# A change to a kernel

A Trainium2 kernel in raw Bass. Each change is traced through the code before it is run; then its result is given, and at the end why.

## The inputs

From the reference program:

~~~python
kernel_name = 'mk_xattn_ffn_d2_seqx_r8_992da3'
~~~

The reference program's inputs, by name, type and shape:

~~~text
x: float32 [128, 64, 128]
ctx_1024: float32 [128, 64, 128]
itok_BxS2_0_2047: int32 [128, 64]
mask_SxS2_bk1: bool [64, 64]
mask_BxS2_bf0: bool [128, 64]
L0_xattn_Wq: float32 [128, 128]
L0_xattn_bq: float32 [128]
L0_xattn_Wk: float32 [128, 128]
L0_xattn_bk: float32 [128]
L0_xattn_Wv: float32 [128, 128]
L0_xattn_bv: float32 [128]
L0_xattn_Wo: float32 [128, 128]
L0_xattn_bo: float32 [128]
L0_ffn_Wg: float32 [128, 8]
L0_ffn_W1: float32 [8, 128, 512]
L0_ffn_W2: float32 [8, 512, 128]
L1_xattn_Wq: float32 [128, 128]
L1_xattn_bq: float32 [128]
L1_xattn_Wk: float32 [128, 128]
L1_xattn_bk: float32 [128]
L1_xattn_Wv: float32 [128, 128]
L1_xattn_bv: float32 [128]
L1_xattn_Wo: float32 [128, 128]
L1_xattn_bo: float32 [128]
L1_ffn_W_fc: float32 [512, 128]
L1_ffn_W_proj: float32 [128, 512]
~~~

## The kernel

This version passes the check below. Parts that the changes do not touch are left out, as marked.

~~~python
from contextlib import ExitStack
import concourse.bass as bass
from concourse import mybir
ALU = mybir.AluOpType
ACT = mybir.ActivationFunctionType
AX = mybir.AxisListType
F32 = mybir.dt.float32
BF16 = mybir.dt.bfloat16
U8 = mybir.dt.uint8
U32 = mybir.dt.uint32
P = 128
BATCH, SEQ, DIM = 128, 64, 128
HEADS, HEAD = 16, 8
TOKENS = BATCH * SEQ
TILES = 4
CHUNK = TILES * P
CHUNKS = TOKENS // CHUNK
HALVES = 2 * TILES
HH = HEADS // 2
PAIRS = HEADS // 2
VW = 2 * (HEAD + 1)
EXPERTS, FF = 8, 512
FC = FF // P
# ... lines 24 to 29 stand in the diff
    with ctx:
        def sb(name, shape, dt=F32):
            return ctx.enter_context(nc.sbuf_tensor(name, shape, dt))
        def sem(name):
            return ctx.enter_context(nc.semaphore(name))
        bank = [ctx.enter_context(nc.psum_tensor(f"bank{i}", [P, 512], F32)) for i in range(8)]
        x = sb("x", [P, CHUNKS * TILES, DIM])
        ident = sb("ident", [P, P])
# ... lines 38 to 50 stand in the diff
        attn_words = sb("attn_words", [P, SEQ // 4], U32)
        mask_add = sb("mask_add", [P, CHUNKS * TILES, SEQ], BF16)
        stats = sb("stats", [P, TILES, 6])
# ... lines 54 to 58 left out
        rstd = sb("rstd", [P, TILES])
        square = sb("square", [P, TILES])
        x_bias = [sb(f"x_bias{i}", [P, TILES, DIM]) for i in range(2)]
        xhat = sb("xhat", [P, TILES, DIM])
        xT = sb("xT", [P, CHUNK])
# ... lines 64 to 70 stand in the diff
        shifted = [sb(f"shifted{i}", [P, HH, SEQ]) for i in range(2)]
        probsT = [sb(f"probsT{i}", [P, 4, P]) for i in range(2)]
        rsum = sb("rsum", [P, HEADS])
        o_norm = sb("o_norm", [P, DIM])
        oT = sb("oT", [P, P])
        logits = sb("logits", [P, TILES, EXPERTS])
# ... lines 77 to 94 stand in the diff
        s_out = [sem(f"s_out{i}") for i in range(2)]
        s_setup = sem("s_setup")
# ... lines 97 to 101 left out
        for l in range(2):
            for name in ("ctx_in0", "ctx_in1", "ctx_turned", "x_turned", "k_made", "q_made", "v_made", "scores",
# ... lines 104 to 111 stand in the diff
        def tiles_of(t, c):
# ... lines 113 to 118 stand in the diff
                sp.dma_start(dst, src, **how).then_inc(landed[0], 16)
            landed = [s_first]
            const(ident[:, :], d["ident"])
            const(head_mask[:, :], d["head_mask"])
            sp.dma_start(ctx_in[0][:, :, :], ctx_d[:, 0:TILES, :]).then_inc(A[0]["ctx_in0"], 16)
            sp.dma_start(x[:, 0:TILES, :], x_d[:, 0:TILES, :]).then_inc(s_x[0], 16)
# ... lines 125 to 136 left out
            sp.dma_start(ctx_in[1][:, :, :], ctx_d[:, TILES:2 * TILES, :]).then_inc(A[0]["ctx_in1"], 16)
            for b in range(2):
                const(attn_words[64 * b:64 * b + 64, :], d["attn_mask"])
# ... lines 140 to 148 stand in the diff
                for p in range(2):
                    c = 2 * i + p
                    sp.wait_ge(s_x[p], 16 * (i + 1))
# ... lines 152 to 157 stand in the diff
            with sp.Fori(0, CHUNKS // 2 - 1) as i:
                for p in range(2):
                    sp.wait_ge(A[1]["ctx_turned"], 2 * i + p + 1)
                    sp.dma_start(ctx_in[p][:, :, :], chunk_of(ctx_d, 2 * i + p + 2)).then_inc(A[1][f"ctx_in{p}"], 16)
            with sp.Fori(0, CHUNKS // 2) as i:
                for p in range(2):
                    sp.wait_ge(F["out"], 2 * i + p + 1)
# ... lines 165 to 177 stand in the diff
                    dve.memset(v_ext[p][64 * h2:64 * h2 + 64, :, :, h2 * (HEAD + 1) + HEAD], 1.0)
            dve.wait_ge(s_first, N_FIRST)
            dve.tensor_copy(identb[:, :], ident[:, :]).then_inc(s_setup, 1)
            def make_masks():
                dve.wait_ge(s_const, N_CONST)
                am = attn_words[:, :].bitcast(U8).rearrange("p (a k) -> p a k", a=1)
                for c in range(0, CHUNKS * TILES, CHUNKS):
                    part = slice(c, c + CHUNKS)
                    dve.tensor_tensor(mask_add[:, part, :], pad_words[:, part, :].bitcast(U8),
                                      am.broadcast_to([P, CHUNKS, SEQ]), ALU.max)
# ... lines 188 to 193 stand in the diff
            def mean_var(done):
                for j in range(TILES):
                    last = dve.bn_aggr(meanvar[:, j, :], stats[:, j, :])
                last.then_inc(done, 1)
            def attention(l):
# ... lines 199 to 232 left out
                def residual(c, p):
                    dve.wait_ge(s["wo"], c + 1)
# ... lines 235 to 241 stand in the diff
                        if u == 0 and not first:
                            invert_sums(c - 1, 3)
# ... lines 244 to 247 left out
                        dve.drain()
# ... lines 249 to 254 left out
                        if u == 0 and not last:
                            if l == 0:
                                dve.wait_ge(s_x[1 - p], 16 * i)
                            take_stats(c + 1)
                        if u == 1 and not last:
# ... lines 260 to 265 stand in the diff
                    dve.drain()
                    normalise()
                dve.wait_ge(s["bias"], 1)
                dve.tensor_tensor(b_o[l][:, :], b_o[l][:, :], bank[7][:, 0:DIM], ALU.add).then_inc(s["bias"], 1)
                if l == 0:
                    dve.wait_ge(s_x[0], 16)
                take_stats(0)
# ... lines 273 to 296 stand in the diff
                dve.tensor_tensor(above[:, :, :, :], other, own, ALU.is_gt)
# ... lines 298 to 350 stand in the diff
                for t in range(STEPS - 1):
                    dve.scalar_tensor_tensor(out=mem[:, :], in0=neg[t][:, :], scalar=-BETA, in1=y_sb[p][:, :],
# ... lines 353 to 355 left out
                    dve.drain()
# ... lines 357 to 401 left out
        def _(pool):
# ... lines 403 to 405 left out
            def layer_norm(c, s):
                pool.wait_ge(s["stats"], c + 1)
                pool.tensor_tensor(var[:, :], meanvar[:, :, 1], eps[:, :], ALU.add)
                pool.drain()
                pool.tensor_tensor(rstd[:, :], var[:, :], power[:, :], ALU.pow)
                pool.drain()
                pool.tensor_tensor(square[:, :], rstd[:, :], rstd[:, :], ALU.mult)
                pool.drain()
                pool.tensor_tensor(square[:, :], square[:, :], var[:, :], ALU.mult)
                pool.drain()
                pool.tensor_scalar(square[:, :], square[:, :], -0.5, 1.5, ALU.mult, ALU.add)
                pool.drain()
                pool.tensor_tensor(rstd[:, :], rstd[:, :], square[:, :], ALU.mult)
                pool.drain()
                pool.tensor_tensor(square[:, :], meanvar[:, :, 0], rstd[:, :], ALU.mult)
                pool.drain()
# ... lines 422 to 443 stand in the diff
        @block.scalar
        def _(act):
            def copy(dst, src):
                return act.activation(dst, src, ACT.Copy)
            def norm(c, s):
                act.wait_ge(s["rstd"], c + 1)
                for j, t in enumerate(tiles_of(x, c)):
                    last = act.activation(xhat[:, j, :], t, ACT.Identity, scale=rstd[:, j:j + 1],
                                          bias=shift[:, j:j + 1])
                last.then_inc(s["xhat"], 1)
            act.wait_ge(s_first, N_FIRST)
            act.wait_ge(s_setup, 1)
            def attention(l):
# ... lines 457 to 476 left out
                def take_x(c):
                    act.wait_ge(s["x_turned"], c + 1)
                    copy(xT[:, :], bank[5][:, :]).then_inc(s["x_evac"], 1)
# ... lines 480 to 503 left out
                def chunk(c, p, first, last):
# ... lines 505 to 547 left out
            def take_x(c, s):
                act.wait_ge(s["x_turned"], c + 1)
                copy(xT[:, :], bank[4][:, :]).then_inc(s["x_evac"], 1)
# ... lines 551 to 571 stand in the diff
                    relu(hid[p][:, f, :], FC * c + f, F, f)
                for f in range(FC):
                    if f == 0:
                        act.wait_ge(F["relu"], FC * (c + 1))
                    act.activation(hid[p][:, f, :], hid[p][:, f, :], ACT.Square).then_inc(F["square"], 1)
# ... lines 577 to 605 left out
        def _(pe):
            pe.wait_ge(s_first, N_FIRST)
            pe.wait_ge(s_setup, 1)
            def turn(dst, src, done):
                for j in range(TILES):
                    last = pe.transpose(dst[:, j * P:(j + 1) * P], src[:, j, :], ident[:, :])
                last.then_inc(done, 1)
            def attention(l):
# ... lines 614 to 677 left out
                def project_o(c, j, first=False):
# ... lines 679 to 681 left out
                    ins = pe.matmul(bank[7][:, j * P:(j + 1) * P], oT[:, :], wo, start=True, stop=True)
                    if j == TILES - 1:
                        ins.then_inc(s["wo"], 1)
                def chunk(c, i, p, first, last):
# ... lines 686 to 744 left out
                turn_o(CHUNKS - 1, 3, 6)
# ... lines 746 to 792 stand in the diff
                for f in range(FC):
                    if not first:
                        pe.wait_ge(F["relu"], FC * c + f + 1 - FC)
                    pe.matmul(bank[f][:, :], w_fc[:, f * P:(f + 1) * P], xT[:, :],
                              start=True, stop=True).then_inc(F["hidden"], 1)
# ... lines 798 to 800 left out
            def spiking_down(c, p, first):
# ... lines 802 to 804 left out
                for j in range(TILES):
                    for f in range(FC):
                        ins = pe.matmul(bank[6][:, j * P:(j + 1) * P], hid[p][:, f, j * P:(j + 1) * P],
                                        w_proj[:, f, :], start=(f == 0), stop=(f == FC - 1))
                ins.then_inc(F["y"], 1)
            def count(c, p, first):
# ... lines 811 to 813 left out
                for t in range(STEPS):
                    ins = pe.matmul(bank[5][:, :], identb[:, :], spikes[p][:, t, :], start=(t == 0),
# ... lines 816 to 840 left out
def kernel(x, ctx_1024, itok_BxS2_0_2047, mask_SxS2_bk1, mask_BxS2_bf0,
# ... lines 842 to 850 left out
    arrays = {
# ... lines 852 to 858 left out
        "Wg": lay(L0_ffn_Wg), "W1": lay(L0_ffn_W1), "W2": lay(L0_ffn_W2),
# ... lines 860 to 865 stand in the diff
    d = {n: nc.dram_tensor(f"in_{n}", a.shape, mybir.dt.from_np(a.dtype), kind="ExternalInput").ap()
# ... lines 867 to 871 left out
~~~

## The check

Each version is built for the chip and then run in the instruction-level simulator with its race detector on. The run must end, and the outputs must be finite and agree with the reference within bounds. A version can fail by a data race, a semaphore race, a deadlock, NaN or inf, wrong values, a read of memory that it has not written, or a refusal by the build. The simulator fills memory that was never written with NaN and refuses most reads of bytes that still belong to an earlier tile. The race detector takes semaphore waits and drains, with what follows from them, as order. Queue order serves between TensorE's matmuls and transposes, except in the row-tile case below; on another engine it does not order a compute instruction's write after an earlier compute instruction's read, whatever the distance. It also counts as data races, when nothing orders them, two engines on one PSUM bank and 32-partition quadrant, reads included; two matmuls from different row tiles of one tiling mode into one bank and quadrant; and two Pool instructions in which different Q7 cores both read or both write the same 16 partitions, the cores being counted from each operand's start partition. A wait on an engine's compute instruction covers its earlier compute instructions. Most reads of SBUF or PSUM bytes last written under another tensor's name are refused, padding included.

## Change 1, to the kernel above

~~~diff
--- before.py
+++ after.py
@@ -24,6 +24,14 @@
 SCALE = HEAD ** -0.5
 EPS = 1e-5
 MASKED = -3.0e38
+TOP = 2
+ROWS = 256
+HALF_ROWS = ROWS // P
+BLOCKS = (TOP * TOKENS + EXPERTS * (ROWS - 1)) // ROWS
+REGION = TOKENS
+SPARE = EXPERTS * REGION
+UNUSED = SPARE + ROWS
+SCRATCH = UNUSED + EXPERTS * ROWS
 STEPS, BETA, THRESHOLD = 5, 0.9, 1.0
 def program(nc, d):
     ctx = ExitStack()
@@ -38,13 +46,20 @@
         identb = sb("identb", [P, P], BF16)
         head_mask = sb("head_mask", [P, HH])
         lower = sb("lower", [P, EXPERTS, EXPERTS])
+        before = sb("before", [P, P])
+        beforeb = sb("beforeb", [P, P], BF16)
+        onesb = sb("onesb", [P, P], BF16)
+        region = sb("region", [P, EXPERTS])
+        starts = sb("starts", [P, REGION // ROWS])
+        block_no = sb("block_no", [P, 1])
+        tail_rows = sb("tail_rows", [P, HALF_ROWS, EXPERTS])
+        unused = sb("unused", [P, HALF_ROWS, EXPERTS])
         w_attn = [sb(f"w_attn{l}", [P, 4, DIM]) for l in range(2)]
         b_qk = [sb(f"b_qk{l}", [P, 2, 2]) for l in range(2)]
         b_v = [sb(f"b_v{l}", [P, 1]) for l in range(2)]
         b_o = [sb(f"b_o{l}", [P, DIM]) for l in range(2)]
         w_gate = sb("w_gate", [P, EXPERTS])
-        w1 = sb("w1", [P, EXPERTS, FF])
-        w2 = sb("w2", [P, EXPERTS * FC, DIM])
+        w12 = sb("w12", [P, 2, EXPERTS, FF])
         w_fc = sb("w_fc", [P, FF])
         w_proj = sb("w_proj", [P, FC, DIM])
         pad_words = sb("pad_words", [P, CHUNKS * TILES, SEQ // 4], U32)
@@ -64,7 +79,8 @@
         ctx_in = [sb(f"ctx_in{i}", [P, TILES, DIM]) for i in range(2)]
         ctxT = sb("ctxT", [P, CHUNK])
         kT = sb("kT", [P, 2 * TILES, SEQ])
-        k_masked = [sb(f"k_masked{i}", [P, 2 * TILES, HH, SEQ]) for i in range(2)]
+        room = [sb(f"room{i}", [P, 2 * TILES * HH * SEQ]) for i in range(2)]
+        k_masked = [room[i][:, :].rearrange("p (a h k) -> p a h k", a=2 * TILES, h=HH) for i in range(2)]
         q_masked = sb("q_masked", [P, TILES, 2, P])
         v_ext = [sb(f"v_ext{i}", [P, TILES * 2, PAIRS, VW]) for i in range(2)]
         row_max = [sb(f"row_max{i}", [P, HH]) for i in range(2)]
@@ -77,18 +93,59 @@
         above = sb("above", [P, TILES, EXPERTS, EXPERTS])
         equal = sb("equal", [P, TILES, EXPERTS, EXPERTS])
         rank = sb("rank", [P, TILES, EXPERTS])
+        chosen = sb("chosen", [P, TOP, TILES, EXPERTS])
+        selected = sb("selected", [P, TILES, EXPERTS], BF16)
+        seen = sb("seen", [P, EXPERTS], BF16)
+        tile_sum = sb("tile_sum", [P, EXPERTS])
+        place = sb("place", [P, TILES, EXPERTS])
+        picked = sb("picked", [P, TOP, TILES, EXPERTS])
         top = sb("top", [P, TILES])
         gsum = sb("gsum", [P, TILES])
         ssum = sb("ssum", [P, TILES])
         gexp = sb("gexp", [P, TILES, EXPERTS])
-        comb = sb("comb", [P, TILES, EXPERTS])
+        top_exp = sb("top_exp", [P, TOP, TILES])
+        row = sb("row", [P, TOP, TILES])
+        to_row = sb("to_row", [P, TOP, TILES], U32)
+        rows_to = sb("rows_to", [P, TOP, TILES], U32)
+        row_of = sb("row_of", [P, CHUNKS, TOP * TILES])
+        result_row = sb("result_row", [P, CHUNKS, TOP * TILES], U32)
+        moved = sb("moved", [P, EXPERTS])
+        moved_by = sb("moved_by", [P, CHUNKS, TOP * TILES])
+        weight_of = sb("weight_of", [P, CHUNKS, TOP * TILES])
+        counts = sb("counts", [P, EXPERTS])
+        nblocks = sb("nblocks", [P, EXPERTS])
+        started = sb("started", [P, EXPERTS, REGION // ROWS])
+        first_block = sb("first_block", [P, EXPERTS])
+        earlier = sb("earlier", [P, EXPERTS, EXPERTS])
+        within = sb("within", [P, EXPERTS])
+        active = sb("active", [P, EXPERTS])
+        active_in = sb("active_in", [P, EXPERTS])
+        candidate = sb("candidate", [P, EXPERTS])
+        block_info = sb("block_info", [P, 3])
+        block_row = sb("block_row", [1, P], U32)
+        block_expert = sb("block_expert", [1, P], U32)
+        tail = sb("tail", [P, HALF_ROWS, EXPERTS])
+        tail_in = sb("tail_in", [P, HALF_ROWS, EXPERTS])
+        tail_to = sb("tail_to", [P, HALF_ROWS, EXPERTS], U32)
+        zeros = sb("zeros", [P, DIM])
+        x_in = [sb(f"x_in{i}", [P, HALF_ROWS, DIM]) for i in range(2)]
+        x_inT = [sb(f"x_inT{i}", [P, ROWS]) for i in range(2)]
         hid = [sb(f"hid{i}", [P, FC, CHUNK]) for i in range(2)]
-        acc = sb("acc", [P, TILES, DIM])
-        y_sb = [sb(f"y_sb{i}", [P, CHUNK]) for i in range(2)]
-        mem = sb("mem", [P, CHUNK])
-        neg = [sb(f"neg{t}", [P, CHUNK]) for t in range(STEPS)]
-        spikes = [sb(f"spikes{i}", [P, STEPS, CHUNK], BF16) for i in range(2)]
-        result = [sb(f"result{i}", [P, TILES, DIM]) for i in range(2)]
+        w_now = [hid[i][:, 0:2, :] for i in range(2)]
+        hidden_e = [hid[i][:, 2:4, :].rearrange("p a (b t) -> p (a b) t", t=ROWS) for i in range(2)]
+        y_out = [sb(f"y_out{i}", [P, HALF_ROWS, DIM]) for i in range(2)]
+        rows_now = [sb(f"rows_now{i}", [P, TOP * TILES], U32) for i in range(2)]
+        y_in = [sb(f"y_in{i}", [P, TOP * TILES, DIM]) for i in range(2)]
+        n = (STEPS + 1) * CHUNK
+        neg = [room[0][:, t * CHUNK:(t + 1) * CHUNK] for t in range(STEPS)]
+        mem = room[0][:, STEPS * CHUNK:n]
+        y_sb = [room[0][:, n + i * CHUNK:n + (i + 1) * CHUNK] for i in range(2)]
+        n = STEPS * CHUNK // 2
+        spikes = [room[1][:, i * n:(i + 1) * n].bitcast(BF16).rearrange("p (t q) -> p t q", t=STEPS) for i in range(2)]
+        result = [room[1][:, 2 * n + i * CHUNK:2 * n + (i + 1) * CHUNK].rearrange("p (j d) -> p j d", j=TILES)
+                  for i in range(2)]
+        by_expert = nc.dram_tensor("by_expert", (SCRATCH, DIM), F32).ap()
+        results = nc.dram_tensor("results", (BLOCKS * ROWS, DIM), F32).ap()
         s_first = sem("s_first")
         s_const = sem("s_const")
         s_x = [sem(f"s_x{i}") for i in range(2)]
@@ -104,8 +161,11 @@
                          "turned", "pv", "o_turned", "wo", "ctx_evac", "x_evac", "k_evac", "k_ready", "q_ready",
                          "exp", "o_evac", "stats", "rstd", "xhat", "x_bias", "sub", "o_norm", "v_ready", "residual", "bias"):
                 A[l][name] = sem(f"s{l}_{name}")
-        M = {n: sem(f"sm_{n}") for n in ("stats", "rstd", "xhat", "x_turned", "x_evac", "gate", "dist", "gexp", "hidden", "relu",
-                                         "y", "added")}
+        R = {n: sem(f"sr_{n}") for n in ("stats", "rstd", "xhat", "x_turned", "x_evac", "gate", "dist", "gexp",
+                                         "selected", "place", "rows", "scattered", "seen", "counts",
+                                         "tails", "zeroed", "info", "turned_info", "table", "result_rows")}
+        E = {n: sem(f"se_{n}") for n in ("in0", "in1", "turned", "evac", "weights", "hidden", "relu", "y", "out",
+                                         "stored0", "stored1", "gathered0", "gathered1", "added")}
         F = {n: sem(f"sf_{n}") for n in ("stats", "rstd", "xhat", "spikes", "count",  "x_turned", "x_evac", "hidden", "relu", "square", "y", "y_evac",
                                          "out")}
         block = ctx.enter_context(nc.Block())
@@ -113,6 +173,8 @@
             return [t[:, bass.ds(c * TILES + j, 1), :].rearrange("p a d -> p (a d)") for j in range(TILES)]
         def chunk_of(t, c):
             return t[:, bass.ds(c * TILES, TILES), :]
+        N_FIRST = 16 * (2 + 4 + 4 + 1 + 1)
+        N_CONST = 16 * (4 + 4 + 1 + 1 + 4 + 12 + 1)
         @block.sync
         def _(sp):
             def const(dst, src, **how):
@@ -140,9 +202,16 @@
                 m = d["pad_mask"].rearrange("(a n b) k -> a b n k", a=1, b=2)[:, b, :, :]
                 const(pad_words[64 * b:64 * b + 64, :, :], m.broadcast_to([64, CHUNKS * TILES, SEQ // 4]))
             const(lower[:, :, :], d["lower"])
+            const(before[:, :], d["before"])
+            const(region[:, :], d["region"])
+            const(starts[:, :], d["starts"])
+            const(block_no[:, :], d["block_no"])
+            const(tail_rows[:, :, :], d["tail_rows"])
+            const(unused[:, :, :], d["unused"])
             const(w_gate[:, :], d["Wg"])
-            const(w1[:, :, :], d["W1"].rearrange("e c f -> c e f"))
-            const(w2[:, :, :], d["W2"].rearrange("e (s f) c -> f (e s) c", f=P))
+            const(w12[:, 0, :, :], d["W1"].rearrange("e c f -> c e f"))
+            const(w12[:, 1, :, :].rearrange("p e (s c) -> p (e s) c", s=FC),
+                  d["W2"].rearrange("e (s f) c -> f (e s) c", f=P))
             const(w_fc[:, :], d["W_fcT"])
             const(w_proj[:, :, :], d["W_projT"].rearrange("(s f) c -> f s c", f=P))
             with sp.Fori(0, CHUNKS // 2 - 1) as i:
@@ -152,6 +221,29 @@
                     sp.dma_start(chunk_of(x, c + 2), chunk_of(x_d, c + 2)).then_inc(s_x[p], 16)
                     sp.wait_ge(A[0]["ctx_turned"], c + 1)
                     sp.dma_start(ctx_in[p][:, :, :], chunk_of(ctx_d, c + 2)).then_inc(A[0][f"ctx_in{p}"], 16)
+            sp.wait_ge(s_setup, 1)
+            const(by_expert[SPARE:SPARE + ROWS, :].rearrange("(n p) d -> p n d", p=P),
+                  zeros[:, :].rearrange("p (a d) -> p a d", a=1).broadcast_to([P, HALF_ROWS, DIM]))
+            sp.wait_ge(s_const, N_CONST)
+            sp.wait_ge(R["scattered"], 16 * TOP * TILES * CHUNKS)
+            sp.wait_ge(R["zeroed"], 16 * HALF_ROWS * EXPERTS)
+            sp.wait_ge(R["table"], 1)
+            rows = [sp.alloc_register(f"load_row{i}") for i in range(2)]
+            def load_block(p, r, turned):
+                if turned is not None:
+                    sp.wait_ge(E["turned"], turned)
+                at = sp.snap(r, min_val=0, max_val=UNUSED - ROWS)
+                sp.dma_start(x_in[p][:, :, :], by_expert[bass.ds(at, ROWS), :].rearrange("(n p) d -> p n d", p=P))\
+                  .then_inc(E[f"in{p}"], 16)
+            sp.load(rows, block_row[0:1, 0:2])
+            for p in range(2):
+                load_block(p, rows[p], None)
+            with sp.Fori(0, BLOCKS // 2 - 1) as i:
+                sp.load(rows, block_row[0:1, bass.ds(2 * i + 2, 2)])
+                for p in range(2):
+                    load_block(p, rows[p], 2 * i + p + 1)
+            sp.load(rows, block_row[0:1, BLOCKS - 1:BLOCKS + 1])
+            load_block(0, rows[0], BLOCKS - 2)
             sp.wait_ge(A[0]["ctx_turned"], CHUNKS)
             for p in range(2):
                 sp.dma_start(ctx_in[p][:, :, :], chunk_of(ctx_d, p)).then_inc(A[1][f"ctx_in{p}"], 16)
@@ -165,13 +257,14 @@
                     sp.dma_start(chunk_of(out_d, 2 * i + p), result[p][:, :, :]).then_inc(s_out[p], 16)
             for p in range(2):
                 sp.wait_ge(s_out[p], 16 * (CHUNKS // 2))
-        N_FIRST = 16 * (2 + 4 + 4 + 1 + 1)
-        N_CONST = 16 * (4 + 4 + 1 + 1 + 4 + 6)
         @block.vector
         def _(dve):
             dve.memset(q_masked[:, :, :, :], 0.0)
             for p in range(2):
                 dve.memset(v_ext[p][:, :, :, :], 0.0)
+            dve.memset(zeros[:, :], 0.0)
+            dve.memset(onesb[:, :], 1.0)
+            dve.memset(seen[:, :], 0.0)
             dve.drain()
             for p in range(2):
                 for h2 in range(2):
@@ -188,6 +281,16 @@
                 dve.drain()
                 dve.tensor_scalar(mask_add[:, :, :], mask_add[:, :, :], MASKED, None, ALU.mult)\
                    .then_inc(s_setup, 1)
+            def add_expert(c, slot, p, i):
+                if slot == 0:
+                    dve.wait_ge(E[f"gathered{p}"], 16 * TOP * TILES * (i + 1))
+                for j, t in enumerate(tiles_of(x, c)):
+                    k = slot * TILES + j
+                    w = weight_of[:, bass.ds(c, 1), k:k + 1].rearrange("p a b -> p (a b)")
+                    last = dve.scalar_tensor_tensor(out=t, in0=y_in[p][:, k, :], scalar=w, in1=t,
+                                                    op0=ALU.mult, op1=ALU.add)
+                if slot == TOP - 1:
+                    last.then_inc(E["added"], 1)
             def take_stats(c):
                 for j, t in enumerate(tiles_of(x, c)):
                     dve.bn_stats(stats[:, j, :], t)
@@ -235,7 +338,7 @@
                     dve.wait_ge(s["x_bias"], c + 1)
                     dve.tensor_tensor(chunk_of(x, c), bank[7][:, :].rearrange("p (j d) -> p j d", j=TILES),
                                       x_bias[p][:, :, :], ALU.add).then_inc(s["residual"], 1)
-                def chunk(c, i, p, first, last):
+                def chunk(c, i, p, first, last, ahead):
                     top_score(c, 0)
                     for u in range(HALVES):
                         before = (u - 4) // 2 if u in (4, 6) else 3 if u == 0 and not first else None
@@ -260,6 +363,8 @@
                             mean_var(s["stats"])
                         if u + 1 < HALVES:
                             top_score(c, u + 1)
+                        if l == 1 and u in (5, 6) and ahead is not None:
+                            add_expert(c + 2, u - 5, p, ahead)
                         if u in (3, 4, 5) and not last:
                             mask_k(c + 1, 1 - p, (range(4, 6), range(6, 7), range(7, 8))[u - 3])
                     invert_sums(c, 2)
@@ -273,24 +378,28 @@
                 dve.drain()
                 mean_var(s["stats"])
                 mask_k(0, 0, range(HH // 2, HH))
-                chunk(0, 1, 0, True, False)
-                with dve.Fori(0, CHUNKS // 2 - 1) as i:
+                chunk(0, 1, 0, True, False, 1)
+                with dve.Fori(0, CHUNKS // 2 - 2) as i:
                     for p in range(2):
-                        chunk(2 * i + 1 + p, i + 2, 1 - p, False, False)
-                chunk(CHUNKS - 1, 0, 1, False, True)
+                        chunk(2 * i + 1 + p, i + 2, 1 - p, False, False, i + 1 + p)
+                chunk(CHUNKS - 3, CHUNKS // 2, 1, False, False, CHUNKS // 2 - 1)
+                chunk(CHUNKS - 2, CHUNKS // 2, 0, False, False, None)
+                chunk(CHUNKS - 1, 0, 1, False, True, None)
                 invert_sums(CHUNKS - 1, 3)
                 dve.drain()
                 normalise()
                 residual(CHUNKS - 1, 1)
                 dve.drain()
             attention(0)
-            make_masks()
-            def route(c):
-                dve.wait_ge(M["gate"], c + 1)
+            full = [P, TILES, EXPERTS, EXPERTS]
+            top_full = [P, TOP, TILES, EXPERTS]
+            def split(t):
+                return t.rearrange("p (a j) e -> p a j e", a=1).broadcast_to(top_full)
+            def choose(c):
+                dve.wait_ge(R["gate"], c + 1)
                 dve.tensor_copy(logits[:, :, :], bank[5][:, 0:TILES * EXPERTS].rearrange("p (j e) -> p j e", j=TILES))
                 dve.drain()
                 dve.tensor_reduce(top[:, :], logits[:, :, :], AX.X, ALU.max)
-                full = [P, TILES, EXPERTS, EXPERTS]
                 other = logits[:, :, :].rearrange("p j (a e) -> p j a e", a=1).broadcast_to(full)
                 own = logits[:, :, :].rearrange("p j (e a) -> p j e a", a=1).broadcast_to(full)
                 low = lower[:, :, :].rearrange("p (a e) f -> p a e f", a=1).broadcast_to(full)
@@ -298,53 +407,164 @@
                 dve.tensor_tensor(equal[:, :, :, :], other, own, ALU.is_equal)
                 dve.drain()
                 t = top[:, :].rearrange("p (j a) -> p j a", a=1).broadcast_to([P, TILES, EXPERTS])
-                dve.tensor_tensor(gexp[:, :, :], logits[:, :, :], t, ALU.subtract).then_inc(M["dist"], 1)
+                dve.tensor_tensor(gexp[:, :, :], logits[:, :, :], t, ALU.subtract).then_inc(R["dist"], 1)
                 dve.tensor_tensor(equal[:, :, :, :], equal[:, :, :, :], low, ALU.mult)
                 dve.drain()
                 dve.tensor_tensor(above[:, :, :, :], above[:, :, :, :], equal[:, :, :, :], ALU.add)
                 dve.drain()
                 dve.tensor_reduce(rank[:, :, :], above[:, :, :, :], AX.X, ALU.add)
                 dve.drain()
-                dve.tensor_scalar(rank[:, :, :], rank[:, :, :], 1.5, None, ALU.is_lt)
-                dve.drain()
-                dve.wait_ge(M["gexp"], c + 1)
+                dve.tensor_scalar(selected[:, :, :], rank[:, :, :], TOP - 0.5, None, ALU.is_lt)\
+                   .then_inc(R["selected"], 1)
+                for k in range(TOP):
+                    dve.tensor_scalar(chosen[:, k, :, :], rank[:, :, :], float(k), None, ALU.is_equal)
+            def weights(c):
+                dve.drain()
+                dve.wait_ge(R["gexp"], c + 1)
                 dve.tensor_reduce(gsum[:, :], gexp[:, :, :], AX.X, ALU.add)
-                dve.tensor_tensor(comb[:, :, :], gexp[:, :, :], rank[:, :, :], ALU.mult)
-                dve.drain()
-                dve.tensor_reduce(ssum[:, :], comb[:, :, :], AX.X, ALU.add)
-                dve.drain()
-                dve.scalar_tensor_tensor(out=ssum[:, :], in0=gsum[:, :], scalar=1e-9, in1=ssum[:, :],
+                dve.tensor_tensor(picked[:, :, :, :], chosen[:, :, :, :], split(gexp[:, :, :]), ALU.mult)
+                dve.drain()
+                dve.tensor_reduce(top_exp[:, :, :], picked[:, :, :, :], AX.X, ALU.add)
+                dve.drain()
+                dve.scalar_tensor_tensor(out=ssum[:, :], in0=gsum[:, :], scalar=1e-9, in1=top_exp[:, 0, :],
                                          op0=ALU.mult, op1=ALU.add)
                 dve.drain()
+                dve.tensor_tensor(ssum[:, :], ssum[:, :], top_exp[:, 1, :], ALU.add)
+                dve.drain()
                 dve.reciprocal(ssum[:, :], ssum[:, :])
                 dve.drain()
-                r = ssum[:, :].rearrange("p (j a) -> p j a", a=1).broadcast_to([P, TILES, EXPERTS])
-                dve.tensor_tensor(comb[:, :, :], comb[:, :, :], r, ALU.mult)
-                dve.drain()
-            def experts(c, last):
-                route(c)
-                dve.tensor_copy(acc[:, :, :], chunk_of(x, c))
-                for e in range(EXPERTS):
+                r = ssum[:, :].rearrange("p (a j) -> p a j", a=1).broadcast_to([P, TOP, TILES])
+                w = weight_of[:, bass.ds(c, 1), :].rearrange("p a (k j) -> p (a k) j", k=TOP)
+                dve.tensor_tensor(w, top_exp[:, :, :], r, ALU.mult)
+            def find_rows(c):
+                dve.wait_ge(R["place"], c + 1)
+                dve.tensor_reduce(tile_sum[:, :], selected[:, :, :].rearrange("p j e -> p e j"), AX.X, ALU.add)
+                first_row = region[:, :].rearrange("p (a e) -> p a e", a=1).broadcast_to([P, TILES, EXPERTS])
+                dve.tensor_tensor(place[:, :, :], bank[6][:, 0:TILES * EXPERTS].rearrange("p (j e) -> p j e", j=TILES),
+                                  first_row, ALU.add)
+                dve.drain()
+                dve.tensor_tensor(seen[:, :], seen[:, :], tile_sum[:, :], ALU.add).then_inc(R["seen"], 1)
+                dve.tensor_tensor(picked[:, :, :, :], chosen[:, :, :, :], split(place[:, :, :]), ALU.mult)
+                dve.drain()
+                dve.tensor_reduce(row[:, :, :], picked[:, :, :, :], AX.X, ALU.add)
+                dve.drain()
+            def put_rows(c):
+                dve.tensor_copy(to_row[:, :, :], row[:, :, :]).then_inc(R["rows"], 1)
+                dve.tensor_copy(row_of[:, bass.ds(c, 1), :], row[:, :, :].rearrange("p (a k) j -> p a (k j)", a=1))
+            def route(c, last, first=False):
+                choose(c)
+                if not last:
+                    take_stats(c + 1)
                     dve.drain()
-                    dve.wait_ge(M["y"], EXPERTS * c + e + 1)
-                    for j in range(TILES):
-                        ins = dve.scalar_tensor_tensor(out=acc[:, j, :], in0=bank[6 + e % 2][:, j * P:j * P + P],
-                                                       scalar=comb[:, j, e:e + 1], in1=acc[:, j, :],
-                                                       op0=ALU.mult, op1=ALU.add)
-                    ins.then_inc(M["added"], 1)
-                    if e == 3 and not last:
-                        take_stats(c + 1)
-                        dve.drain()
-                        mean_var(M["stats"])
-                dve.drain()
-                dve.tensor_copy(chunk_of(x, c), acc[:, :, :])
-                dve.drain()
+                    mean_var(R["stats"])
+                weights(c)
+                find_rows(c)
+                if not first:
+                    dve.wait_ge(R["scattered"], 16 * TOP * TILES * c)
+                put_rows(c)
+            dve.wait_ge(s_const, N_CONST)
             take_stats(0)
-            dve.drain()
-            mean_var(M["stats"])
-            with dve.Fori(0, CHUNKS - 1) as c:
-                experts(c, False)
-            experts(CHUNKS - 1, True)
+            dve.tensor_copy(beforeb[:, :], before[:, :]).then_inc(s_setup, 1)
+            dve.drain()
+            mean_var(R["stats"])
+            route(0, False, True)
+            with dve.Fori(1, CHUNKS - 1) as c:
+                route(c, False)
+            route(CHUNKS - 1, True)
+            def each(t, n):
+                return t[:, :].rearrange("p (e a) -> p e a", a=1).broadcast_to([P, EXPERTS, n])
+            def halves(t):
+                return t[:, :].rearrange("p (a e) -> p a e", a=1).broadcast_to([P, HALF_ROWS, EXPERTS])
+            dve.wait_ge(R["counts"], 1)
+            dve.tensor_copy(counts[:, :], bank[6][:, 0:EXPERTS])
+            dve.drain()
+            n = REGION // ROWS
+            dve.tensor_tensor(started[:, :, :], starts[:, :].rearrange("p (a n) -> p a n", a=1)
+                              .broadcast_to([P, EXPERTS, n]), each(counts, n), ALU.is_lt)
+            dve.tensor_tensor(tail[:, :, :], tail_rows[:, :, :], halves(counts), ALU.add)
+            dve.drain()
+            dve.tensor_reduce(nblocks[:, :], started[:, :, :], AX.X, ALU.add)
+            dve.drain()
+            dve.tensor_scalar(active[:, :], nblocks[:, :], float(ROWS), None, ALU.mult)
+            dve.drain()
+            dve.tensor_tensor(tail_in[:, :, :], tail[:, :, :], halves(active), ALU.is_lt)
+            dve.tensor_tensor(tail[:, :, :], tail[:, :, :], halves(region), ALU.add)
+            dve.drain()
+            dve.tensor_tensor(tail[:, :, :], tail[:, :, :], unused[:, :, :], ALU.subtract)
+            dve.drain()
+            dve.tensor_tensor(tail[:, :, :], tail[:, :, :], tail_in[:, :, :], ALU.mult)
+            dve.drain()
+            dve.tensor_tensor(tail_to[:, :, :], tail[:, :, :], unused[:, :, :], ALU.add).then_inc(R["tails"], 1)
+            n_others = nblocks[:, :].rearrange("p (a e) -> p a e", a=1).broadcast_to([P, EXPERTS, EXPERTS])
+            dve.tensor_tensor(earlier[:, :, :], lower[:, :, :], n_others, ALU.mult)
+            dve.drain()
+            dve.tensor_reduce(first_block[:, :], earlier[:, :, :], AX.X, ALU.add)
+            dve.drain()
+            dve.tensor_scalar(within[:, :], first_block[:, :], -1.0, block_no[:, 0:1], ALU.mult, ALU.add)
+            dve.drain()
+            dve.tensor_tensor(active_in[:, :], within[:, :], nblocks[:, :], ALU.is_lt)
+            dve.scalar_tensor_tensor(out=candidate[:, :], in0=within[:, :], scalar=float(ROWS), in1=region[:, :],
+                                     op0=ALU.mult, op1=ALU.add)
+            dve.drain()
+            dve.scalar_tensor_tensor(out=active[:, :], in0=within[:, :], scalar=0.0, in1=active_in[:, :],
+                                     op0=ALU.is_ge, op1=ALU.mult)
+            dve.drain()
+            dve.tensor_tensor(candidate[:, :], candidate[:, :], active[:, :], ALU.mult)
+            dve.tensor_tensor(active_in[:, :], region[:, :], active[:, :], ALU.mult)
+            dve.tensor_reduce(block_info[:, 2:3], active[:, :], AX.X, ALU.add)
+            dve.drain()
+            dve.tensor_reduce(block_info[:, 0:1], candidate[:, :], AX.X, ALU.add)
+            dve.tensor_reduce(block_info[:, 1:2], active_in[:, :], AX.X, ALU.add)
+            dve.drain()
+            dve.tensor_scalar(block_info[:, 2:3], block_info[:, 2:3], 0.5, float(SPARE), ALU.is_lt, ALU.mult)
+            dve.tensor_scalar(block_info[:, 1:2], block_info[:, 1:2], 1.0 / REGION, None, ALU.mult)
+            dve.drain()
+            dve.tensor_tensor(block_info[:, 0:1], block_info[:, 0:1], block_info[:, 2:3], ALU.add)\
+               .then_inc(R["info"], 1)
+            dve.wait_ge(R["turned_info"], 1)
+            dve.tensor_copy(block_row[:, :], bank[6][0:1, 0:P]).then_inc(R["table"], 1)
+            dve.tensor_copy(block_expert[:, :], bank[6][0:1, P:2 * P]).then_inc(R["table"], 1)
+            dve.drain()
+            dve.tensor_scalar(moved[:, :], nblocks[:, :], -float(ROWS), float(REGION), ALU.mult, ALU.add)
+            dve.drain()
+            for e in reversed(range(1, EXPERTS)):
+                dve.tensor_scalar(moved_by[:, :, :], row_of[:, :, :], float(e * REGION), moved[:, e - 1:e],
+                                  ALU.is_ge, ALU.mult)
+                dve.drain()
+                dve.tensor_tensor(row_of[:, :, :], row_of[:, :, :], moved_by[:, :, :], ALU.subtract)
+                dve.drain()
+            dve.tensor_copy(result_row[:, :, :], row_of[:, :, :]).then_inc(R["result_rows"], 1)
+            experts_now = [dve.alloc_register(f"expert{i}") for i in range(2)]
+            def lay_weights(b, p, r, first):
+                if not first:
+                    dve.wait_ge(E["y"], b - 1)
+                e = dve.snap(r, min_val=0, max_val=EXPERTS - 1)
+                dve.tensor_copy(w_now[p][:, :, :], w12[:, :, bass.ds(e, 1), :].rearrange("p k a f -> p (k a) f"))\
+                   .then_inc(E["weights"], 1)
+            def take_tokens(b, p, first):
+                dve.wait_ge(E["turned"], b + 1)
+                if not first:
+                    dve.wait_ge(E["hidden"], 2 * (b - 1))
+                dve.tensor_copy(x_inT[p][:, :], bank[4 + p][:, 0:ROWS]).then_inc(E["evac"], 1)
+            dve.load(experts_now, block_expert[0:1, 0:2])
+            for p in range(2):
+                take_tokens(p, p, True)
+                lay_weights(p, p, experts_now[p], True)
+            with dve.Fori(1, BLOCKS // 2) as i:
+                dve.load(experts_now, block_expert[0:1, bass.ds(2 * i, 2)])
+                for p in range(2):
+                    take_tokens(2 * i + p, p, False)
+                    lay_weights(2 * i + p, p, experts_now[p], False)
+            dve.load(experts_now, block_expert[0:1, BLOCKS - 1:BLOCKS + 1])
+            take_tokens(BLOCKS - 1, 0, False)
+            lay_weights(BLOCKS - 1, 0, experts_now[0], False)
+            make_masks()
+            dve.wait_ge(E["out"], BLOCKS)
+            for c in range(2):
+                add_expert(c, 0, c, 0)
+                dve.drain()
+                add_expert(c, 1, c, 0)
+                dve.drain()
             attention(1)
             def spiking(c, p, last):
                 dve.wait_ge(F["y_evac"], c + 1)
@@ -422,22 +642,58 @@
                 pool.tensor_scalar(shift[:, :], square[:, :], -1.0, None, ALU.mult).then_inc(s["rstd"], 1)
             def attention(l):
                 s = A[l]
-                def chunk(c, p, first):
+                def chunk(c, p, first, ahead):
                     layer_norm(c, s)
                     if not first:
                         pool.wait_ge(s["residual"], c - 1)
                     bo = b_o[l][:, :].rearrange("p (a d) -> p a d", a=1).broadcast_to([P, TILES, DIM])
                     pool.tensor_tensor(x_bias[p][:, :, :], chunk_of(x, c), bo, ALU.add).then_inc(s["x_bias"], 1)
+                    if l == 1 and ahead:
+                        gather(c + 2, p, False)
+                if l == 1:
+                    gather(0, 0, True)
+                    gather(1, 1, True)
                 pool.wait_ge(s["bias"], 2)
                 for p in range(2):
-                    chunk(p, p, True)
-                with pool.Fori(1, CHUNKS // 2) as i:
+                    chunk(p, p, True, True)
+                with pool.Fori(1, CHUNKS // 2 - 1) as i:
                     for p in range(2):
-                        chunk(2 * i + p, p, False)
+                        chunk(2 * i + p, p, False, True)
+                for p in range(2):
+                    chunk(CHUNKS - 2 + p, p, False, False)
             attention(0)
             pool.wait_ge(s_const, N_CONST)
-            with pool.Fori(0, CHUNKS) as c:
-                layer_norm(c, M)
+            def scatter(c):
+                pool.wait_ge(R["rows"], c + 1)
+                pool.tensor_tensor(rows_to[:, :, :], to_row[:, :, :],
+                                   zeros[:, 0:TOP * TILES].bitcast(U32).rearrange("p (k j) -> p k j", k=TOP), ALU.add)
+                pool.drain()
+                for k in range(TOP):
+                    for j in range(TILES):
+                        pool.indirect_dma_start(by_expert[:, :], bass.IndirectOffsetOnAxis(
+                            ap=rows_to[:, k, j:j + 1], axis=0), xhat[:, j, :], None).then_inc(R["scattered"], 16)
+            layer_norm(0, R)
+            with pool.Fori(0, CHUNKS - 1) as c:
+                layer_norm(c + 1, R)
+                scatter(c)
+            scatter(CHUNKS - 1)
+            pool.wait_ge(R["tails"], 1)
+            for k in range(HALF_ROWS):
+                for e in range(EXPERTS):
+                    pool.indirect_dma_start(by_expert[:, :], bass.IndirectOffsetOnAxis(
+                        ap=tail_to[:, k, e:e + 1], axis=0), zeros[:, :], None).then_inc(R["zeroed"], 16)
+            def gather(c, p, first):
+                if not first:
+                    pool.wait_ge(E["added"], c - 1)
+                rows = result_row[:, bass.ds(c, 1), :].rearrange("p a k -> p (a k)")
+                pool.tensor_tensor(rows_now[p][:, :], rows, zeros[:, 0:TOP * TILES].bitcast(U32), ALU.add)
+                pool.drain()
+                for k in range(TOP * TILES):
+                    pool.indirect_dma_start(y_in[p][:, k, :], None, results[:, :], bass.IndirectOffsetOnAxis(
+                        ap=rows_now[p][:, k:k + 1], axis=0)).then_inc(E[f"gathered{p}"], 16)
+            pool.wait_ge(R["result_rows"], 1)
+            pool.wait_ge(E["stored0"], 16 * (BLOCKS // 2 + 1))
+            pool.wait_ge(E["stored1"], 16 * (BLOCKS // 2))
             attention(1)
             with pool.Fori(0, CHUNKS) as c:
                 layer_norm(c, F)
@@ -551,21 +807,49 @@
             def relu(dst, n, s, slot):
                 act.wait_ge(s["hidden"], n + 1)
                 act.activation(dst, bank[slot][:, :], ACT.Relu).then_inc(s["relu"], 1)
-            def experts(c, last):
-                act.wait_ge(M["dist"], c + 1)
-                act.activation(gexp[:, :, :], gexp[:, :, :], ACT.Exp).then_inc(M["gexp"], 1)
-                for e in range(EXPERTS):
-                    for f in range(FC):
-                        relu(hid[e % 2][:, f, :], EXPERTS * FC * c + FC * e + f, M, f)
+            def route(c, last):
+                act.wait_ge(R["dist"], c + 1)
+                act.activation(gexp[:, :, :], gexp[:, :, :], ACT.Exp).then_inc(R["gexp"], 1)
                 if not last:
-                    norm(c + 1, M)
-                    take_x(c + 1, M)
+                    act.wait_ge(R["scattered"], 16 * TOP * TILES * (c + 1))
+                    norm(c + 1, R)
+                    take_x(c + 1, R)
             act.wait_ge(s_const, N_CONST)
-            norm(0, M)
-            take_x(0, M)
+            norm(0, R)
+            take_x(0, R)
             with act.Fori(0, CHUNKS - 1) as c:
-                experts(c, False)
-            experts(CHUNKS - 1, True)
+                route(c, False)
+            route(CHUNKS - 1, True)
+            def take_hidden(b, p, first):
+                if not first:
+                    act.wait_ge(E["y"], b - 1)
+                for k in range(2):
+                    act.wait_ge(E["hidden"], 2 * b + k + 1)
+                    act.activation(hidden_e[p][:, 2 * k:2 * k + 2, :],
+                                   bank[2 * p + k][:, :].rearrange("p (f t) -> p f t", f=2), ACT.Relu)\
+                       .then_inc(E["relu"], 1)
+            def take_result(b, p, i):
+                act.wait_ge(E["y"], b + 1)
+                if i is not None:
+                    act.wait_ge(E[f"stored{p}"], 16 * i)
+                copy(y_out[p][:, :, :], bank[6 + p][:, 0:ROWS].rearrange("p (n d) -> p n d", n=HALF_ROWS))\
+                    .then_inc(E["out"], 1)
+            def store_result(b, p):
+                act.wait_ge(E["out"], b + 1)
+                act.dma_start(results[bass.ds(b * ROWS, ROWS), :].rearrange("(n p) d -> p n d", p=P), y_out[p][:, :, :])\
+                   .then_inc(E[f"stored{p}"], 16)
+            take_hidden(0, 0, True)
+            for p in range(2):
+                take_hidden(1 + p, 1 - p, p == 0)
+                take_result(p, p, None)
+                store_result(p, p)
+            with act.Fori(1, BLOCKS // 2) as i:
+                for p in range(2):
+                    take_hidden(2 * i + p + 1, 1 - p, False)
+                    take_result(2 * i + p, p, i)
+                    store_result(2 * i + p, p)
+            take_result(BLOCKS - 1, 0, BLOCKS // 2)
+            store_result(BLOCKS - 1, 0)
             attention(1)
             def hidden(c, p):
                 for f in range(FC):
@@ -746,47 +1030,86 @@
                 project_o(CHUNKS - 1, 3)
             attention(0)
             def gate(c):
-                pe.wait_ge(M["x_evac"], c + 1)
+                pe.wait_ge(R["x_evac"], c + 1)
                 for j in range(TILES):
                     last = pe.matmul(bank[5][:, j * EXPERTS:(j + 1) * EXPERTS], xT[:, j * P:(j + 1) * P],
                                      w_gate[:, :], start=True, stop=True)
-                last.then_inc(M["gate"], 1)
-            def up(c, e, first):
-                for f in range(FC):
-                    if not (first and e == 0):
-                        pe.wait_ge(M["relu"], EXPERTS * FC * c + FC * e + f + 1 - FC)
-                    pe.matmul(bank[f][:, :], w1[:, e, f * P:(f + 1) * P], xT[:, :],
-                              start=True, stop=True).then_inc(M["hidden"], 1)
-            def down(c, e, first):
-                if not (first and e < 2):
-                    pe.wait_ge(M["added"], EXPERTS * c + e + 1 - 2)
-                pe.wait_ge(M["relu"], EXPERTS * FC * c + FC * (e + 1))
-                for j in range(TILES):
-                    for f in range(FC):
-                        last = pe.matmul(bank[6 + e % 2][:, j * P:(j + 1) * P], hid[e % 2][:, f, j * P:(j + 1) * P],
-                                         w2[:, e * FC + f, :], start=(f == 0), stop=(f == FC - 1))
-                last.then_inc(M["y"], 1)
-            def experts(c, first, last):
-                for e in range(EXPERTS):
-                    up(c, e, first)
-                    if e >= 1:
-                        down(c, e - 1, first)
-                if not last:
-                    pe.wait_ge(M["xhat"], c + 2)
-                    turn(bank[4], xhat, M["x_turned"])
-                down(c, EXPERTS - 1, first)
-                if not last:
-                    gate(c + 1)
+                last.then_inc(R["gate"], 1)
+            def count_before(c, first):
+                if not first:
+                    pe.wait_ge(R["seen"], c)
+                pe.wait_ge(R["selected"], c + 1)
+                out = bank[6][:, 0:TILES * EXPERTS].rearrange("p (j e) -> p j e", j=TILES)
+                pe.matmul(out, beforeb[:, :], selected[:, :, :], start=True, stop=False)
+                for j in range(TILES - 1):
+                    pe.matmul(out[:, j + 1:TILES, :], onesb[:, :],
+                              selected[:, j:j + 1, :].broadcast_to([P, TILES - 1 - j, EXPERTS]), start=False, stop=False)
+                pe.matmul(out, onesb[:, :], seen[:, :].rearrange("p (a e) -> p a e", a=1)
+                          .broadcast_to([P, TILES, EXPERTS]), start=False, stop=True).then_inc(R["place"], 1)
             pe.wait_ge(s_const, N_CONST)
             pe.wait_ge(s_setup, 2)
-            pe.wait_ge(M["xhat"], 1)
-            turn(bank[4], xhat, M["x_turned"])
+            pe.wait_ge(R["xhat"], 1)
+            turn(bank[4], xhat, R["x_turned"])
             gate(0)
-            experts(0, True, False)
-            with pe.Fori(1, CHUNKS - 1) as c:
-                experts(c, False, False)
-            experts(CHUNKS - 1, False, True)
-            pe.wait_ge(M["added"], EXPERTS * CHUNKS)
+            count_before(0, True)
+            with pe.Fori(1, CHUNKS) as c:
+                pe.wait_ge(R["xhat"], c + 1)
+                turn(bank[4], xhat, R["x_turned"])
+                gate(c)
+                count_before(c, False)
+            pe.wait_ge(R["seen"], CHUNKS)
+            pe.matmul(bank[6][:, 0:EXPERTS], onesb[:, :], seen[:, :], start=True, stop=True).then_inc(R["counts"], 1)
+            pe.wait_ge(R["info"], 1)
+            for k in range(2):
+                last = pe.transpose(bank[6][0:1, k * P:(k + 1) * P], block_info[:, k:k + 1], ident[:, :])
+            last.then_inc(R["turned_info"], 1)
+            pe.wait_ge(R["table"], 2)
+            def turn_block(b, p, i, first):
+                pe.wait_ge(E[f"in{p}"], 16 * (i + 1))
+                if not first:
+                    pe.wait_ge(E["evac"], b - 1)
+                for j in range(HALF_ROWS):
+                    last = pe.transpose(bank[4 + p][:, j * P:(j + 1) * P], x_in[p][:, j, :], ident[:, :])
+                last.then_inc(E["turned"], 1)
+            def up(b, p, first):
+                pe.wait_ge(E["evac"], b + 1)
+                pe.wait_ge(E["weights"], b + 1)
+                for k in range(2):
+                    if not first:
+                        pe.wait_ge(E["relu"], 2 * (b - 2) + k + 1)
+                    for f in range(2):
+                        s = slice((2 * k + f) * P, (2 * k + f + 1) * P)
+                        last = pe.matmul(bank[2 * p + k][:, f * ROWS:(f + 1) * ROWS], w_now[p][:, 0, s],
+                                         x_inT[p][:, :], start=True, stop=True)
+                    last.then_inc(E["hidden"], 1)
+            def down(b, p, first):
+                if not first:
+                    pe.wait_ge(E["out"], b - 1)
+                pe.wait_ge(E["relu"], 2 * (b + 1))
+                for j in range(HALF_ROWS):
+                    for f in range(FC):
+                        last = pe.matmul(bank[6 + p][:, j * P:(j + 1) * P], hidden_e[p][:, f, j * P:(j + 1) * P],
+                                         w_now[p][:, 1, f * P:(f + 1) * P], start=(f == 0), stop=(f == FC - 1))
+                last.then_inc(E["y"], 1)
+            turn_block(0, 0, 0, True)
+            up(0, 0, True)
+            turn_block(1, 1, 0, True)
+            for p in range(2):
+                up(1 + p, 1 - p, p == 0)
+                turn_block(2 + p, p, 1, False)
+                down(p, p, True)
+            with pe.Fori(1, BLOCKS // 2 - 1) as i:
+                for p in range(2):
+                    up(2 * i + 1 + p, 1 - p, False)
+                    turn_block(2 * i + 2 + p, p, i + 1, False)
+                    down(2 * i + p, p, False)
+            up(BLOCKS - 2, 1, False)
+            turn_block(BLOCKS - 1, 0, BLOCKS // 2, False)
+            down(BLOCKS - 3, 0, False)
+            up(BLOCKS - 1, 0, False)
+            down(BLOCKS - 2, 1, False)
+            down(BLOCKS - 1, 0, False)
+            pe.wait_ge(E["out"], BLOCKS)
             attention(1)
             def spiking_up(c, first):
                 pe.wait_ge(F["x_evac"], c + 1)
@@ -860,6 +1183,13 @@
         "W_fcT": lay(np.asarray(L1_ffn_W_fc).T), "W_projT": lay(np.asarray(L1_ffn_W_proj).T),
         "ident": np.eye(P, dtype=np.float32),
         "head_mask": (np.arange(P)[:, None] % 64 // HEAD == np.arange(HH)[None, :]).astype(np.float32),
+        "before": np.triu(np.ones((P, P), np.float32), 1),
+        "region": np.tile(np.arange(EXPERTS, dtype=np.float32) * REGION, (P, 1)),
+        "starts": np.tile(np.arange(0, REGION, ROWS, dtype=np.float32), (P, 1)),
+        "block_no": np.arange(P, dtype=np.float32)[:, None].copy(),
+        "tail_rows": np.tile(np.arange(ROWS, dtype=np.float32).reshape(HALF_ROWS, P).T[:, :, None], (1, 1, EXPERTS)),
+        "unused": (UNUSED + np.arange(EXPERTS * ROWS, dtype=np.float32).reshape(EXPERTS, HALF_ROWS, P)
+                   .transpose(2, 1, 0)).astype(np.float32),
         "lower": np.broadcast_to(np.tril(np.ones((EXPERTS, EXPERTS), np.float32), -1), (P, EXPERTS, EXPERTS)).copy(),
     }
     nc = bacc.Bacc("TRN2", target_bir_lowering=False, num_devices=1)
~~~

### Trace

1. Hunks in order.
- Constants: ROWS 256, BLOCKS = (16384 + 2040)//256 = 71, SPARE 65536, UNUSED 65792, SCRATCH 67840.
- SBUF: routing tables are added, `w12` replaces `w1`/`w2`, `room` is shared by `k_masked` and the spiking buffers, and `hid` by `w_now`/`hidden_e`. DRAM `by_expert` and `results` are new.
- Semaphores: `R` and `E` replace `M`, and N_CONST changes.
- sp: new constants, spare rows and block loads.
- DVE: `add_expert`, `choose`, `weights`, `find_rows`, block tables, weight copies. Pool: scatter, zeroing, gather.
- Act: hidden, result and store. PE: `count_before`, block matmuls. Host: new arrays.

2. Does N_CONST match? The tail of the list is lower, before, region, starts, block_no, tail_rows, unused, w_gate, two halves of w12, w_fc and w_proj, which is 12, plus the spare-row store. The old tail of 6 becomes 12+1. The store reads `zeros`, memset and drained before `s_setup` reaches 1. It matches.

3. Do the shared buffers fit? `room` is 4096 floats. room[0] holds 6·512 + 2·512 = 4096; room[1] holds 2·1280 + 2·512 = 3584. Both views keep one tensor name. A rough SBUF sum of the large buffers (x 32 KiB, w12 32, room 32, hid 16, v_ext 9, mask_add 8, y_in 8, and the rest) is near 197 KiB against about 208 usable, so space closes. The spiking writes of `y_sb` follow PE's `F["y"]`, after its attention reads.

4. Counting matmuls, c = 0, 1, 15. `beforeb` is upper triangular with offset 1, giving an exclusive count; the next three matmuls add earlier tiles, and the last adds `seen`. The first has start=True over all 32 columns of bank 6. PE waits `R["seen"] >= c`, incremented after `place` has read bank 6 and a drain. `selected` is rewritten only after `R["place"]` c+1. `seen` per partition is at most 64, exact in BF16. This closes.

5. Scatter. Can `rows_to` or `xhat` be overwritten early? `put_rows(c)` waits `R["scattered"]` 128·c, so pool's `rows` wait carries that order to `rows_to`. Act waits 128·(c+1) before `norm(c + 1)`. At c=1 these are 128 and 256. `meanvar` for c+1 is written after gate(c), which follows the xhat and rstd of c. Bank 5 is protected by the chain gate, `selected`, `place`. No cycle appears: pool runs layer_norm(c+1) and then scatter(c), whose inputs need only chunk c. Rows stay below 65536.

6. Table values. `nblocks` is ceil(count/256), with a sum of at most 71. Inactive tails map to UNUSED + e·256 + k·128 + p, at most 67839. An inactive block reads the spare row base 65536, the snap limit. The reverse `moved` loop leaves an expert-7 row at or above 6·REGION after its first subtraction, so each lower step still applies. Values are sound.

7. Table ordering on DVE. After a drain, these lines follow:
`dve.tensor_tensor(tail_in[:, :, :], tail[:, :, :], halves(active), ALU.is_lt)`
`dve.tensor_tensor(tail[:, :, :], tail[:, :, :], halves(region), ALU.add)`
`dve.drain()`
The first reads all 16 floats per partition of `tail`; the second writes the same 16. Does anything stand between them? The preceding drain closes only the earlier write of `active`, and the following drain comes after both. There is no semaphore wait. The check says that queue order on an engine other than TensorE does not order a write after an earlier read. The Trainium skill's VectorE page describes a flush between operations but calls it a start-to-start gap, not a visibility fence; it gives no exemption from this detector rule. The pair is unordered under the stated rule. It is straight-line code, met once on every run.

8. Do neighbouring groups have the same shape? `candidate` is written and `active_in` is read before the drain ahead of their rewrites. `active` is rewritten after several drains from `tail_in`'s read. In the block_info group the reduces and the scalings are separated by drains. In `weights`, the reads and rewrites of `picked` and `ssum` are drained, and in the `moved_by` loop both operations are. The `tail` pair is the exception.

9. Expert pipeline, numbers. sp loads block b after turned b-1; its loop of 34 trips covers 2..69, and the last load waits 69. PE's loop ends with turn 69 and down 67, then up 69, turn 70 (in0 at 16·36), down 68, up 70, down 69, down 70. DVE covers 0..70. `lay_weights(b)` waits y b-1, that is down(b-2), which PE issues before up(b): for b=2, down(0) precedes up(2). `take_tokens(b)` waits hidden 2(b-1). No deadlock.

10. Results. Act stores even blocks 36 times and odd ones 35; pool waits 16·36 and 16·35. `y_out` reuse waits 16·i. These close.

11. Gather. Chunk 0 adds chunk 2 after gathered0 reaches 256. Loop trip i=0, p=0 is chunk 1, adding chunk 3 with ahead 1 and gathered1 at 256; chunk 13 adds chunk 15 at 1024. Gather(c+2) waits `added` c+1, which DVE reaches in chunk c-2. Closed.

12. Masks. `make_masks` now raises `s_setup` to 3, while PE waits only for 2. It stands before DVE's attention(1), whose K masking PE needs for scores. The mask-reading line is left out, so nothing is decided there.

13. Weighing: values, counts, space and pipelines hold. The one certain fault is the undrained rewrite of `tail` straight after `tail_in` reads it, the same bytes on DVE. The forecast is a data race, reported once the expert counts are turned into tail rows.

Verdict before the run: it fails with a data race (chance of passing: 20 in 100).

### Result

The version passed the check.

## Why change 1 passed

A near version was refused by the build:

~~~text
AssertionError: tensor_tensor on nc.gpsimd: an integer max needs in0, in1 and out of one dtype, got dt.float32, dt.float32 and dt.uint32 (neuron-cc: NCC_EBIR028 "Integer TensorTensor operation max requires matching dtypes for all operands"); convert first, or use nc.vector.tensor_tensor
  line 1195, in kernel: program(nc, d)
  line 612, in program: @block.gpsimd
  line 668, in _: scatter(c)
  line 659, in scatter: pool.tensor_tensor(rows_to[:, :, :], to_row[:, :, :], to_row[:, :, :], ALU.max)
~~~

From that version to this one (the hunks that bear on the fault; 9 others are left out):

~~~diff
--- before.py
+++ after.py
@@ -107,7 +106,10 @@
         top_exp = sb("top_exp", [P, TOP, TILES])
         row = sb("row", [P, TOP, TILES])
-        to_row = sb("to_row", [P, TOP, TILES])
+        to_row = sb("to_row", [P, TOP, TILES], U32)
         rows_to = sb("rows_to", [P, TOP, TILES], U32)
         row_of = sb("row_of", [P, CHUNKS, TOP * TILES])
+        result_row = sb("result_row", [P, CHUNKS, TOP * TILES], U32)
+        moved = sb("moved", [P, EXPERTS])
+        moved_by = sb("moved_by", [P, CHUNKS, TOP * TILES])
         weight_of = sb("weight_of", [P, CHUNKS, TOP * TILES])
         counts = sb("counts", [P, EXPERTS])
@@ -162,5 +164,5 @@
         R = {n: sem(f"sr_{n}") for n in ("stats", "rstd", "xhat", "x_turned", "x_evac", "gate", "dist", "gexp",
                                          "selected", "place", "rows", "scattered", "seen", "counts",
-                                         "tails", "zeroed", "info", "turned_info", "table")}
+                                         "tails", "zeroed", "info", "turned_info", "table", "result_rows")}
         E = {n: sem(f"se_{n}") for n in ("in0", "in1", "turned", "evac", "weights", "hidden", "relu", "y", "out",
                                          "stored0", "stored1", "gathered0", "gathered1", "added")}
@@ -526,4 +526,13 @@
             dve.tensor_copy(block_expert[:, :], bank[6][0:1, P:2 * P]).then_inc(R["table"], 1)
             dve.drain()
+            dve.tensor_scalar(moved[:, :], nblocks[:, :], -float(ROWS), float(REGION), ALU.mult, ALU.add)
+            dve.drain()
+            for e in reversed(range(1, EXPERTS)):
+                dve.tensor_scalar(moved_by[:, :, :], row_of[:, :, :], float(e * REGION), moved[:, e - 1:e],
+                                  ALU.is_ge, ALU.mult)
+                dve.drain()
+                dve.tensor_tensor(row_of[:, :, :], row_of[:, :, :], moved_by[:, :, :], ALU.subtract)
+                dve.drain()
+            dve.tensor_copy(result_row[:, :, :], row_of[:, :, :]).then_inc(R["result_rows"], 1)
             experts_now = [dve.alloc_register(f"expert{i}") for i in range(2)]
             def lay_weights(b, p, r, first):
@@ -657,5 +666,6 @@
             def scatter(c):
                 pool.wait_ge(R["rows"], c + 1)
-                pool.tensor_tensor(rows_to[:, :, :], to_row[:, :, :], to_row[:, :, :], ALU.max)
+                pool.tensor_tensor(rows_to[:, :, :], to_row[:, :, :],
+                                   zeros[:, 0:TOP * TILES].bitcast(U32).rearrange("p (k j) -> p k j", k=TOP), ALU.add)
                 pool.drain()
                 for k in range(TOP):
@@ -676,10 +686,11 @@
                 if not first:
                     pool.wait_ge(E["added"], c - 1)
-                rows = row_of[:, bass.ds(c, 1), :].rearrange("p a k -> p (a k)")
-                pool.tensor_tensor(rows_now[p][:, :], rows, rows, ALU.max)
+                rows = result_row[:, bass.ds(c, 1), :].rearrange("p a k -> p (a k)")
+                pool.tensor_tensor(rows_now[p][:, :], rows, zeros[:, 0:TOP * TILES].bitcast(U32), ALU.add)
                 pool.drain()
                 for k in range(TOP * TILES):
                     pool.indirect_dma_start(y_in[p][:, k, :], None, results[:, :], bass.IndirectOffsetOnAxis(
                         ap=rows_now[p][:, k:k + 1], axis=0)).then_inc(E[f"gathered{p}"], 16)
+            pool.wait_ge(R["result_rows"], 1)
             pool.wait_ge(E["stored0"], 16 * (BLOCKS // 2 + 1))
             pool.wait_ge(E["stored1"], 16 * (BLOCKS // 2))
~~~

The place easiest to break is Pool's move of row numbers into `rows_to`, the scatter's offsets. The near version had float32 `to_row` and used `ALU.max` into uint32 `rows_to`. The build refused it: an integer max on Pool needs in0, in1 and out of one dtype.

Now `to_row = sb("to_row", [P, TOP, TILES], U32)`, DVE's `dve.tensor_copy(to_row[:, :, :], row[:, :, :])` does the conversion, and Pool adds `zeros[:, 0:TOP * TILES].bitcast(U32)`. All three operands are uint32. The Trainium skill's GPSIMD reference calls such a 32-bit add exact. `zeros` is safe to read: Pool waits `s_const` at N_CONST, which counts the spare-row store that sp issues after `sp.wait_ge(s_setup, 1)`.

The gather's move is treated alike. `result_row` is U32, and `pool.wait_ge(R["result_rows"], 1)` orders its copy before the read. The near build stopped in `scatter`, so the gather's old `max` on `row_of` was not reached.

The `tail_in`/`tail` pair drew no report. The later instruction rewrites `tail` in place, element for element, on the same engine, after the drain that precedes both. Likely the detector accepts this form; nothing printed says why.

On a chip. No chip run of this version is shown, and a pass in the simulator leaves that open.

The trace in hindsight. Step 7 went wrong. It took `dve.tensor_tensor(tail_in[:, :, :], tail[:, :, :], halves(active), ALU.is_lt)` followed by the in-place add on `tail` as a certain race, from the check's wording alone. The absence of a drain was read correctly, and the pair runs once in every run, yet the detector passed it. The wording of the check and this result do not agree on it. The VectorE page does not settle the pair either way: it says that the next operation does not start until the pipe empties, but also that one which is not held starts earlier, and its stale-data measurements concern a read after a write, not a write after a read. Step 13 repeated the claim.

Step 5 followed semaphores and the bound on the rows. It never checked the dtypes of the Pool add; step 2 had covered the writing of `zeros`, but not Pool's read of it, and no step visited `R["result_rows"]`. Step 3's total near 197 KiB rests on an unlisted "rest".

To carry over. When a change moves data with `tensor_tensor` on Pool into a uint32 index tile, check that both inputs and the output share one integer dtype and that a wait, or for Pool's own writes a wait or an explicit drain, covers each input's writer. Do not call an undrained in-place rewrite after a read on the Vector engine a certain report; this one drew none, and that does not show that such a pair is ordered.
